# Unpacking of the 4-bit weight codes: how the packed words are loaded into SBUF and how the Vector engine extracts the two nibbles

A Trainium2 kernel in raw Bass, reviewed for correctness before it was run.

## The reference

~~~python
import numpy as np
import jax
import jax.numpy as jnp
def _softmax(x, axis=-1):
    return jax.nn.softmax(x, axis=axis)
def _gelu(x):
    return jax.nn.gelu(x, approximate=True)
def _silu(x):
    return jax.nn.silu(x)
def _sigmoid(x):
    return jax.nn.sigmoid(x)
def _layernorm(x, axis=-1, eps=1e-05):
    m = jnp.mean(x, axis=axis, keepdims=True)
    v = jnp.var(x, axis=axis, keepdims=True)
    return (x - m) / jnp.sqrt(v + eps)
def _scatter_add(tgt, idx, src, axis=0):
    return tgt.at[idx].add(src)
def _segment_sum(src, seg, n):
    return jax.ops.segment_sum(src, seg, n)
kernel_name = 'mk_macaron_d1_jaxref_r8_4b6b0a'
def setup_inputs(seed: int=0):
    np.random.seed(seed)
    _w = jnp.asarray
    def _L0_attn_setup():
        import jax, jax.numpy as jnp
        import numpy as np
        import math
        D_MODEL = 256
        NUM_HEAD = 16
        HEAD_DIM = D_MODEL // NUM_HEAD
        def _trunc_normal(key, shape, std):
            return jax.random.truncated_normal(key, -3.0, 3.0, shape, dtype=jnp.float32) * std
        key = jax.random.key(seed)
        kx, kp, ko = jax.random.split(key, 3)
        b, s = (4, 256)
        x = jax.random.normal(kx, (b, s, D_MODEL), dtype=jnp.float32)
        sigma_p = math.sqrt(2.0 / (D_MODEL + 3 * D_MODEL))
        w_project = _trunc_normal(kp, (3 * D_MODEL, D_MODEL), sigma_p)
        sigma_o = math.sqrt(2.0 / (D_MODEL + D_MODEL))
        w_out = _trunc_normal(ko, (D_MODEL, D_MODEL), sigma_o)
        return {'x': x, 'w_project': w_project, 'w_out': w_out}
    _L0_attn_in = _L0_attn_setup()
    def _L0_ffn_setup():
        import jax, jax.numpy as jnp
        import numpy as np
        BLOCK_SIZE = 32
        HIDDEN_SIZE = 256
        MLP_DIM = 2048
        NVFP4_LUT = jnp.array([0.0, 0.5, 1.0, 1.5, 2.0, 3.0, 4.0, 6.0, 0.0, -0.5, -1.0, -1.5, -2.0, -3.0, -4.0, -6.0], dtype=jnp.float32)
        def dequant_nvfp4(W_packed, scales, block=BLOCK_SIZE):
            N = W_packed.shape[0]
            low = W_packed & 15
            high = W_packed >> 4 & 15
            idx = jnp.stack([low, high], axis=-1).reshape(N, -1)
            vals = NVFP4_LUT[idx]
            K = vals.shape[1]
            vals = vals.reshape(N, K // block, block) * scales[:, :, None]
            return vals.reshape(N, K)
        key = jax.random.key(seed)
        ks = jax.random.split(key, 7)
        x = jax.random.normal(ks[0], (4, 32, HIDDEN_SIZE), dtype=jnp.float32)
        gate_W_packed = jax.random.randint(ks[1], (MLP_DIM, HIDDEN_SIZE // 2), 0, 32, dtype=jnp.int32)
        gate_scales = jax.random.uniform(ks[2], (MLP_DIM, HIDDEN_SIZE // BLOCK_SIZE), dtype=jnp.float32) * 0.1 + 0.001
        up_W_packed = jax.random.randint(ks[3], (MLP_DIM, HIDDEN_SIZE // 2), 0, 32, dtype=jnp.int32)
        up_scales = jax.random.uniform(ks[4], (MLP_DIM, HIDDEN_SIZE // BLOCK_SIZE), dtype=jnp.float32) * 0.1 + 0.001
        down_W_packed = jax.random.randint(ks[5], (HIDDEN_SIZE, MLP_DIM // 2), 0, 32, dtype=jnp.int32)
        down_scales = jax.random.uniform(ks[6], (HIDDEN_SIZE, MLP_DIM // BLOCK_SIZE), dtype=jnp.float32) * 0.1 + 0.001
        return {'x': x, 'gate_W_packed': gate_W_packed, 'gate_scales': gate_scales, 'up_W_packed': up_W_packed, 'up_scales': up_scales, 'down_W_packed': down_W_packed, 'down_scales': down_scales}
    _L0_ffn_in = _L0_ffn_setup()
    _d = {'L0_attn_x': _L0_attn_in['x'], 'L0_attn_w_project': _L0_attn_in['w_project'], 'L0_attn_w_out': _L0_attn_in['w_out'], 'L0_ffn_gate_W_packed': _L0_ffn_in['gate_W_packed'], 'L0_ffn_gate_scales': _L0_ffn_in['gate_scales'], 'L0_ffn_up_W_packed': _L0_ffn_in['up_W_packed'], 'L0_ffn_up_scales': _L0_ffn_in['up_scales'], 'L0_ffn_down_W_packed': _L0_ffn_in['down_W_packed'], 'L0_ffn_down_scales': _L0_ffn_in['down_scales']}
    _x0 = _d['L0_attn_x']
    _d['L0_attn_x'] = jax.random.normal(jax.random.fold_in(jax.random.key(seed), 1), (1, 2048, 256), dtype=_x0.dtype)
    del _x0
    return _d
def reference(L0_attn_x, L0_attn_w_project, L0_attn_w_out, L0_ffn_gate_W_packed, L0_ffn_gate_scales, L0_ffn_up_W_packed, L0_ffn_up_scales, L0_ffn_down_W_packed, L0_ffn_down_scales):
    def _L0_attn_ref(x, w_project, w_out):
        import jax, jax.numpy as jnp
        import numpy as np
        import math
        D_MODEL = 256
        NUM_HEAD = 16
        HEAD_DIM = D_MODEL // NUM_HEAD
        def _trunc_normal(key, shape, std):
            return jax.random.truncated_normal(key, -3.0, 3.0, shape, dtype=jnp.float32) * std
        b, s, d = x.shape
        qkv = jnp.einsum('bsd,od->bso', x, w_project)
        qkv = qkv.reshape(b, s, 3, NUM_HEAD, HEAD_DIM)
        qkv = jnp.transpose(qkv, (2, 0, 3, 1, 4))
        q, k, v = (qkv[0], qkv[1], qkv[2])
        att = jnp.einsum('bhqd,bhkd->bhqk', q, k) / math.sqrt(HEAD_DIM)
        causal = jnp.triu(jnp.ones((s, s), dtype=bool), k=1)
        att = jnp.where(causal[None, None, :, :], jnp.float32(-1000000000.0), att)
        att = jax.nn.softmax(att, axis=-1)
        out = jnp.einsum('bhqk,bhkd->bhqd', att, v)
        out = jnp.transpose(out, (0, 2, 1, 3)).reshape(b, s, d)
        return jnp.einsum('bsd,od->bso', out, w_out)
    def _L0_ffn_ref(x, gate_W_packed, gate_scales, up_W_packed, up_scales, down_W_packed, down_scales):
        import jax, jax.numpy as jnp
        import numpy as np
        BLOCK_SIZE = 32
        HIDDEN_SIZE = 256
        MLP_DIM = 2048
        NVFP4_LUT = jnp.array([0.0, 0.5, 1.0, 1.5, 2.0, 3.0, 4.0, 6.0, 0.0, -0.5, -1.0, -1.5, -2.0, -3.0, -4.0, -6.0], dtype=jnp.float32)
        def dequant_nvfp4(W_packed, scales, block=BLOCK_SIZE):
            N = W_packed.shape[0]
            low = W_packed & 15
            high = W_packed >> 4 & 15
            idx = jnp.stack([low, high], axis=-1).reshape(N, -1)
            vals = NVFP4_LUT[idx]
            K = vals.shape[1]
            vals = vals.reshape(N, K // block, block) * scales[:, :, None]
            return vals.reshape(N, K)
        B, S, H = x.shape
        xt = x.reshape(B * S, H)
        Wg = dequant_nvfp4(gate_W_packed, gate_scales)
        Wu = dequant_nvfp4(up_W_packed, up_scales)
        Wd = dequant_nvfp4(down_W_packed, down_scales)
        gate = jnp.einsum('th,nh->tn', xt, Wg)
        up = jnp.einsum('th,nh->tn', xt, Wu)
        gelu = jnp.tanh(0.7978845608028654 * (gate + 0.044715 * gate ** 3)) * gate * 0.5 + gate * 0.5
        inter = gelu * up
        out = jnp.einsum('tn,hn->th', inter, Wd)
        return out.reshape(B, S, H)
    x = L0_attn_x
    x = x + 0.5 * _L0_ffn_ref(_layernorm(x, axis=-1), L0_ffn_gate_W_packed, L0_ffn_gate_scales, L0_ffn_up_W_packed, L0_ffn_up_scales, L0_ffn_down_W_packed, L0_ffn_down_scales)
    x = x + _L0_attn_ref(_layernorm(x, axis=-1), L0_attn_w_project, L0_attn_w_out)
    x = x + 0.5 * _L0_ffn_ref(_layernorm(x, axis=-1), L0_ffn_gate_W_packed, L0_ffn_gate_scales, L0_ffn_up_W_packed, L0_ffn_up_scales, L0_ffn_down_W_packed, L0_ffn_down_scales)
    return x
_drawn_inputs = setup_inputs
def setup_inputs(seed=0):
    import zlib
    import numpy as np
    out = dict(_drawn_inputs(seed))
    spreads = {}
    factors = {'L0_attn_w_project': 4.753, 'L0_attn_w_out': 4.92}
    for name, (base, spread) in spreads.items():
        noise = np.random.default_rng([zlib.crc32(name.encode()), seed]).standard_normal(out[name].shape)
        drawn = base * np.exp(spread * noise) if base else spread * noise
        out[name] = jnp.asarray(drawn.astype(out[name].dtype))
    for name, factor in factors.items():
        out[name] = (out[name] * factor).astype(out[name].dtype)
    return out
~~~

## The kernel before

This version passed the check below.

Parts that the change does not touch are left out, as marked.

~~~python
import concourse.bass as bass
from concourse import mybir
from contextlib import ExitStack
def macaron_block(nc, x, w_project, w_out, gate_packed, gate_scales, up_packed, up_scales,
                  down_packed, down_scales, out):
    f32, f16, i32 = mybir.dt.float32, mybir.dt.float16, mybir.dt.int32
    ALU, ACT, AX = mybir.AluOpType, mybir.ActivationFunctionType, mybir.AxisListType
    P = 128
    T, D = x.shape[1], x.shape[2]
    F = gate_packed.shape[0]
    BLK = D // gate_scales.shape[1]
    HEADS, HD = 16, D // 16
    TT = T // P
    CT = 512
    NCH = T // CT
    TPC = CT // P
    NT = F // P
    KT = D // P
    NJ = NT // 2
    EPS = 1e-5
    GH = 4
    NG = HEADS // GH
    NPAIR = HEADS // 2
    BIG = 30000.0
    MSCALE = 256.0
    MSCALE_PAIR = 0x5C005C00
    EXP_SCALE = float(HD) ** -0.5
    X_POW, W_POW, P_POW, V_POW = 11, 12, 14, 6
    I_POW = -8
    FP4_POW = 14
    ctx = ExitStack()
    with ctx:
        def sb(name, shape, dt):
            return ctx.enter_context(nc.sbuf_tensor(name, shape, dt))
        def sem(name):
            return ctx.enter_context(nc.semaphore(name))
        xres = sb("xres", [P, TT * D], f32)
        xT = [sb(f"xT{k}", [P, 2, KT, CT], f16) for k in range(2)]
        wg = sb("wg", [P, 2, KT, F], f16)
        wu = sb("wu", [P, 2, KT, F], f16)
        wd = sb("wd", [P, NT, 2 * D], f16)
        wp = sb("wp", [P, 2, KT, 3 * D], f16)
        wo = sb("wo", [P, KT, 2 * D], f16)
        v1 = sb("v1", [P, TT, HEADS, HD + 1], f32)
        ident = sb("ident", [P, P], f32)
        big_id = sb("big_id", [P, P // 2], f16)
        tri_a = sb("tri_a", [P, 2, P], f16)
        tri_b = sb("tri_b", [P, 2, P], f16)
        sg = sb("sg", [P, NT, D // BLK], f32)
        su = sb("su", [P, NT, D // BLK], f32)
        sd = sb("sd", [P, KT, F // BLK], f32)
        amax = sb("amax", [P, 5], f32)
        amax_top = sb("amax_top", [P, 1], f32)
# ... lines 54 to 71 left out
        recip = su[:, 4:8, :].rearrange("p a b -> p (a b)").rearrange("p (r k) -> p r k", r=2)
        m_split = sb("m_split", [P, 2, 2, 2, 8], f16)
        m_rows = sd[0:32, :, :].rearrange("r k b -> r (k b)").bitcast(f16).rearrange("r (g q) -> r g q", g=2)
        ident16 = sb("ident16", [P, P], f16)
        oT = sb("oT", [P, NG, CT], f32)
        qreg = [sb(f"qreg{k}", [P, NPAIR, CT], f16) for k in range(2)]
        kreg = sb("kreg", [P, NPAIR, T], f16)
        inter = sb("inter", [P, 2, NT, CT], f16)
        wreg = sb("wreg", [P, 8, CT], f32)
        p_ring = inter[:, :, :, :].rearrange("p s n t -> p (s n t)").bitcast(f32)\
            .rearrange("p (k a q) -> p k a q", k=8, a=2)
        att = inter[:, 1, 14:16, :].rearrange("p n t -> p (n t)").bitcast(f32).rearrange("p (r d) -> p r d", r=2)
        attT = inter[:, 0, 14:16, :].rearrange("p n t -> p (n t)")\
            .rearrange("p (r s k q) -> p r s k q", r=2, s=2, k=KT)
        kflat = kreg[:, :, :].rearrange("p a t -> p (a t)").bitcast(i32)
        gate_nat, up_nat, down_nat = (kflat[:, k * 2048:(k + 1) * 2048] for k in range(3))
        proj_nat = kflat[:, 6144:6144 + 1536].bitcast(f32)
        out_nat = kflat[:, 7680:8192].bitcast(f32)
        code_pair = [[oT[:, 2 * k + m, :].bitcast(i32) for m in range(2)] for k in range(2)]
        v_flat = v1[:, :, :, :].rearrange("p a h e -> p (a h e)")
        vals = [v_flat[:, 1024 * k:1024 * (k + 1)] for k in range(4)]
        gelu_ring = wreg[:, 0:3, :]
        prod_ring = wreg[:, 3:6, :]
        yn = wreg[:, 6:8, :].rearrange("p a b -> p (a b)").rearrange("p (n d) -> p n d", d=D)
        qk_flat = oT[:, :, :].bitcast(f16).rearrange("p a b -> p (a b)").rearrange("p (s m t) -> p s m t", s=2, m=4)
        qk_dram = nc.dram_tensor("qk_split", [2, 4, P, T], f16, kind="Internal").ap()
        ps = ctx.enter_context(nc.psum_tensor("ps", [P, 8 * 512], f32))
        def bank(b, n=512, at=0):
            return ps[:, 512 * b + at:512 * b + at + n]
        s_scales, s_down_in = sem("scales_in"), sem("down_packed_in")
        s_packed = [[sem(f"{m}_packed_in{q}") for q in range(4)] for m in ("gate", "up")]
        s_proj_in, s_out_in = sem("proj_in"), sem("w_out_in")
        s_x = [sem(f"x_in{k}") for k in range(NCH)]
# ... lines 105 to 107 left out
        s_pool = sem("pool_step")
        s_dve = sem("dve_step")
        s_amax, s_amax_rows = sem("amax"), sem("amax_in_rows")
        s_amax_diag, s_amax_all = sem("amax_on_diagonal"), sem("amax_on_all_partitions")
# ... lines 112 to 132 left out
        NPIECE = 4
# ... lines 134 to 136 left out
        W_BANKS = 3
        GROUP_AT = (0, 0, 1, 1, 3, 4, 6, 6, 11, 12, 13, 13, 16, 18, 18, 21, 22, 24, 26, 26, 28, 29, 29, 31, 31, 31)
        DECODE_AT = (0, 0, 1, 3, 6, 10, 13, 14, 20, 23)
        OTHER_AT = {10: ("statistics", 0), 12: ("statistics", 1), 14: ("statistics", 2), 16: ("statistics", 3),
# ... lines 141 to 156 left out
        NGRP = NG * NCH
        MAIN = [("ffn", 1), ("ffn", 2), ("attention", 0), ("ffn", 3), ("attention", 1), ("ffn", 4), ("attention", 2),
                ("ffn", 5), ("attention", 3), ("ffn", 6), ("ffn", 7)]
        JOBS = [(0, "x"), (1, "x"), (0, "ffn"), (2, "x"), (1, "ffn"), (3, "x"), (2, "ffn"), (0, "attention"),
                (3, "ffn"), (1, "attention"), (2, "attention"), (3, "attention")]
        INPUT_JOB = [0, 1, 3, 5, 7, 9, 10, 11]
        SLOTTED = ("max", "rows", "o", "split", "project", "transpose", "qk", "v")
# ... lines 164 to 166 left out
        def the_order():
# ... lines 168 to 173 left out
            LAG = 0.35
            FFN_UNITS = 36
# ... lines 176 to 180 left out
            COST = {"rows": (0.1, 0.35), "o": (0.25, 1.0), "split": (0.3, 1.15), "project": (0.8, 1.2),
# ... lines 182 to 239 left out
            def fill_ffn():
                done = 0
                while done < 2:
                    for queue in (chain, project_in, todo):
                        if queue and start_of(queue[-1]) <= pe + 0.05 and (queue[-1][0] != "max" or dve <= pe + 2.0):
                            done += queue[-1][0] not in ("negate", "statistics", "rows")
                            put(queue.pop())
                            break
                    else:
                        return
            def ffn(cc):
# ... lines 251 to 253 left out
                act += 1.3
                job = INPUT_JOB[cc + 1] if cc + 1 < 2 * NCH else None
                asked = job is None
                if cc <= NCH:
                    project_in[:] = [("v", cc - 1, None), ("qk", cc - 1, 1), ("qk", cc - 1, 0), ("transpose", 2 * cc, None),
                                     ("statistics", 2 * cc, None)]
                for n in range(NT):
                    for kind in ("gate", "up"):
                        b = n % 2 + (0 if kind == "gate" else 2)
                        ready = (gelu_end if kind == "gate" else prod_end).get((cc, n - 2), bank_end[b])
                        run("full", 1.3, max(ready, end["transpose", INPUT_JOB[cc]]))
                        order.append((kind, cc, n, None))
                        if kind == "gate":
                            act = gelu_end[cc, n] = max(act, pe + LAG, inter_end.get((cc, n - 3), 0.0)) + 0.69
# ... lines 268 to 276 left out
                    if not asked and n >= 6 and not chain and len(project_in) < 4:
                        put(("statistics", job, None))
                        asked = True
                while project_in:
                    put(project_in.pop())
                act = max(act, prod_end[cc, NT - 1]) + 0.62
                pool = inter_end[cc, NT - 1] = max(pool, act) + 1.15
                if job is not None:
                    if not asked:
                        put(("statistics", job, None))
                    put(("transpose", job, None))
                for m in range(TPC):
                    for k in range(4):
                        ready = inter_end[cc, 4 * k + 3] if m == 0 else 0.0
                        run("full", 1.3, max(ready, gelu_end[cc, 14 + m] if m < 2 else prod_end[cc, 12 + m]))
                        order.append(("down", cc, (m, k), None))
                        if k == 3:
                            dve = bank_end[m] = max(dve, pe + LAG) + 1.0
                        fill_ffn()
            def pv():
# ... lines 297 to 300 left out
                run("columns", 0.03 + 4 * w / 2400, ready)
                order.append(("pv", pv_next, last, None))
                if last:
                    act = end["copy", n] = pv_in_bank = max(act, pe + LAG) + 0.62
# ... lines 305 to 329 left out
            def attention(c):
# ... lines 331 to 334 left out
                for n in range(NG * c, NG * c + NG):
# ... lines 336 to 339 left out
                    for t in range(first_step[n], last_step):
                        j = steps[t][3]
                        w = CT - max(0, P * (j - TPC * c))
                        for hp in range(2):
                            b = 2 * hp
                            run("rows", 0.03 + w / 2400 + 0.07 * (j >= TPC * c), max(bank_end[b], bank_end[b + 1]))
                            act = bank_end[b] = bank_end[b + 1] = max(act, pe + LAG) + 0.18 + 2 * w / 1207
                            exp_end.append(act)
                            order.append(("scores", t, hp, None))
                            if hp == 1 and pv_next < t:
                                pv()
                            credit = fill_attention(bank_end[2 - b], credit + pace(n, (t, hp)))
                while pv_next < last_step:
                    pv()
                for kind, q in (("o", 0), ("o", 1), ("split", 0), ("o", 2), ("split", 1), ("project", 0), ("o", 3),
                                ("split", 2), ("project", 1), ("split", 3), ("project", 2), ("project", 3)):
                    chain.append((kind, TPC * c + q, None))
                chain.reverse()
            for kind, k in MAIN:
                (ffn if kind == "ffn" else attention)(k)
            return order
        order = the_order()
        slots = [(kind, n, u, at) for kind, n, u, at in order if kind in SLOTTED]
        written = {(kind, n): k + 1 for k, (kind, n, _, _) in enumerate(slots) if kind != "max"}
        def in_two(kind, at):
            return kind == "max" and at not in ((4, 5), (6, 7))
        freed_at, place, reads, latest = [], {}, 0, {}
        for kind, n, u, at in slots:
            freed_at.append(max(latest.get(b, 0) for b in at))
            for k, b in enumerate(at):
                latest[b] = reads + (k + 1 if in_two(kind, at) else 1)
            reads += 2 if in_two(kind, at) else 1
            if kind != "max":
                place[kind, n] = reads
        before, seen = [], {"pairs": 0, "groups": 0, "downs": TPC, "slots": 0, "low": 0, "projected": 0}
        for kind, n, u, at in order:
            before.append(dict(seen))
            if kind == "scores":
                seen["pairs"] += 1
            elif kind == "pv" and u:
                seen["groups"] += 1
            elif kind == "down" and u[1] == 3:
                seen["downs"] += 1
            elif kind in SLOTTED:
                seen["slots"] += 1
                if 4 in at:
                    seen["low"] = sum(2 if in_two(x[0], x[3]) else 1 for x in slots[:seen["slots"]])
                if kind == "project":
                    seen["projected"] = seen["slots"]
        def load_packed(queue, m, q):
            dst, src = ((gate_nat, gate_packed), (up_nat, up_packed))[m]
            queue.dma_start(dst[:, 512 * q:512 * q + 512],
                            src.rearrange("(q p r) c -> q p (r c)", p=P, r=TPC)[q]).then_inc(s_packed[m][q], 16)
        def load_scales(queue, dst, src):
            queue.dma_start(dst[:, :, :].rearrange("p (q r) b -> p q (r b)", r=TPC),
                            src.rearrange("(q p r) b -> p q (r b)", p=P, r=TPC)).then_inc(s_scales, 16)
        def load_x(queue, c, tiles, landed):
            queue.dma_start(xres[:, TPC * D * c + D * tiles.start:TPC * D * c + D * tiles.stop]
                            .rearrange("p (n d) -> p n d", d=D),
                            x[0, CT * c + P * tiles.start:CT * c + P * tiles.stop, :]
                            .rearrange("(n p) d -> p n d", p=P)).then_inc(landed, 16)
        ones_row = half_sum[0:3, 0, 0:P]
        @block.sync
        def _(sp):
            load_scales(sp, sg, gate_scales)
            load_packed(sp, 0, 0)
            load_x(sp, 0, slice(2, TPC), s_x_back)
            for q in range(1, NPIECE):
                load_packed(sp, 0, q)
            sp.dma_start(down_nat.rearrange("p (k c) -> p k c", k=KT),
                         down_packed.rearrange("(k p) c -> p k c", p=P)).then_inc(s_down_in, 16)
            sp.dma_start(proj_nat.rearrange("p (m d) -> p m d", d=D),
                         w_project.rearrange("(m p) d -> p m d", p=P)).then_inc(s_proj_in, 16)
            sp.dma_start(out_nat.rearrange("p (m d) -> p m d", d=D),
                         w_out.rearrange("(m p) d -> p m d", p=P)).then_inc(s_out_in, 16)
            for k in range(1, NCH):
                load_x(sp, k, slice(0, TPC), s_x[k])
            def stack_source(c, m0, half, part):
                return qk_dram[part, m0:m0 + 2, :, CT * c:CT * (c + 1)]\
                    .rearrange("m (p a d) t -> a d (m p) t", a=2, d=HD)[half]
            def spread(c):
                cols = slice(CT * c, CT * (c + 1))
                sp.wait_ge(s_slot_read, place["qk", c])
                sp.dma_start(qk_dram[:, :, :, cols].rearrange("s m p t -> p s m t"), qk_flat).then_inc(s_qk_out, 16)
                if c == 0:
                    sp.wait_ge(s_ones, 6)
                sp.wait_ge(s_qk_out, 16 * (c + 1))
                for half in range(2):
                    for row in range(3):
                        r = 64 * half + HD * row
                        sp.dma_start(kreg[r:r + HD, :, cols],
                                     stack_source(c, 2, half, (0, 0, 1)[row])).then_inc(s_kstack[c], 16)
                if c >= 2:
                    sp.wait_ge(s_score, 2 * first_step[NG * (c - 1)])
                for half in range(2):
                    for row in range(3):
                        r = 64 * half + HD * row
                        sp.dma_start(qreg[c % 2][r:r + HD, :, :],
                                     stack_source(c, 0, half, (0, 1, 0)[row])).then_inc(s_qstack[c], 16)
            def load_maxima(n):
                c, g = n // NG, n % NG
                sp.wait_ge(s_slot_read, place["rows", n])
                for a in range(2):
                    r = 64 * a + 3 * HD
                    dst = qreg[c % 2][r:r + 2, 2 * g:2 * g + 2, :].rearrange("r a t -> r (a t)")
                    sp.dma_start(dst.rearrange("r (k q) -> r k q", q=P),
                                 m_rows[16 * a:16 * a + 16, n % 2, :]).then_inc(s_mdma[n % 2], 16)
            def store(c):
                sp.wait_ge(s_resid, 1 + TPC * (NCH + c + 1))
                sp.dma_start(out[0, CT * c:CT * (c + 1), :].rearrange("(n p) d -> p n d", p=P),
                             xres[:, TPC * D * c:TPC * D * (c + 1)].rearrange("p (n d) -> p n d", d=D))\
                  .then_inc(s_store, 16)
            for kind, n, u, at in order:
                if kind == "v":
                    spread(n)
                elif kind == "rows":
                    load_maxima(n)
                elif kind == "down" and n >= NCH and u == (TPC - 1, 3):
                    store(n - NCH)
            sp.wait_ge(s_store, 16 * NCH)
        def normalise(pool, own, job, chunk):
            pool.wait_ge(s_stats, job + 1)
            own(pool.tensor_scalar(neg_mean[:, :], mv[:, :, 0], -1.0, None, ALU.mult))
            own(pool.tensor_scalar(rstd[:, :], mv[:, :, 1], EPS, 2.0 ** (-2 * X_POW), ALU.add, ALU.mult))
            own(pool.tensor_tensor(rstd[:, :], rstd[:, :], minus_half[:, :], ALU.pow))
            if not job:
                pool.sem_inc(s_rstd, 1)
# ... lines 467 to 476 left out
        def _(pool):
            step = [0]
            def own(ins):
                ins.then_inc(s_pool, 1)
                step[0] += 1
                pool.wait_ge(s_pool, step[0])
            own(pool.memset(ones_row, 1.0))
            own(pool.memset(ident[:, :], 0.0))
            pool.affine_select(out=ident[:, :], in_=ident[:, :], compare_op=ALU.not_equal, fill=1.0,
                               base=0, pattern=[[-1, P]], channel_multiplier=1).then_inc(s_const, 1)
            own(pool.memset(minus_half[:, :], -0.5))
            own(pool.memset(ident16[:, :], 0.0))
            own(pool.affine_select(out=ident16[:, :], in_=ident16[:, :], compare_op=ALU.not_equal, fill=1.0,
                                   base=0, pattern=[[-1, P]], channel_multiplier=1))
            pool.wait_ge(s_scales, 48)
            def decoded(n):
                m, q = pieces[n]
                pool.wait_ge(s_code, n + 1)
                if n >= 4:
                    pool.wait_ge(s_wt, 2 * (n - 4) + 2)
                rows = 4 if m < 2 else KT
                codes = [c.bitcast(f16).rearrange("p (r j two) -> p r j two", r=rows, two=2)[:, :, :, 1]
                         for c in code_pair[n % 2]]
                scales = (sg[:, 4 * q:4 * q + 4, :], su[:, 4 * q:4 * q + 4, :], sd[:, :, 16 * q:16 * q + 16])[m]
                for k in range(2):
                    dst = vals[n % 4].rearrange("p (r k j) -> p r k j", r=rows, k=2)[:, :, k, :]\
                        .rearrange("p r (b e) -> p r b e", e=BLK // 2)
                    last = pool.tensor_tensor(
                        dst, codes[k].rearrange("p r (b e) -> p r b e", e=BLK // 2),
                        scales.unsqueeze(3).to_broadcast(list(dst.shape)), ALU.mult)
                last.then_inc(s_vals, 1)
            decoded(0)
            normalise(pool, own, 0, 0)
            decoded(1)
            for kind, n in first:
# ... lines 512 to 517 left out
                elif kind == "normalise":
                    normalise(pool, own, n, JOBS[n][0])
            pool.wait_ge(s_wt, len(groups))
            H = P // 2
            v_half, k_quarter = TT * HEADS * (HD + 1) // 2, NPAIR * T // 2 // 4
            def constants(k):
                if k < 2:
                    pool.memset(v_flat[:, v_half * k:v_half * k + v_half], 1.0).then_inc(s_ones, 1)
                elif k < 6:
                    pool.memset(kflat[:, k_quarter * (k - 2):k_quarter * (k - 1)], MSCALE_PAIR).then_inc(s_ones, 1)
                    if k == 5:
                        pool.memset(tri_a[:, :, :], -BIG)
                        pool.memset(tri_b[:, :, :], -BIG)
                        own(pool.memset(big_id[:, :], 0.0))
                elif k < 8:
                    a = k - 6
# ... lines 534 to 544 left out
            for (kind, n, u, at), had in zip(order, before):
                if kind == "statistics":
                    normalise(pool, own, n, JOBS[n][0])
                elif kind == "up":
                    k = n * NT + u
# ... lines 550 to 558 left out
        def group_banks(k):
            kind, j = groups[k]
            src = w_bank(k).rearrange("p (k n) -> p k n", k=KT)
            if kind in ("gate", "up", "proj"):
                w = {"gate": wg, "up": wu, "proj": wp}[kind]
                return src, [w[:, s, :, 256 * j:256 * j + 256] for s in range(2)]
            w, a = (wd, 2 * j) if kind == "down" else (wo, 0)
            return src, [w[:, a:a + 2, D * s:D * s + D] for s in range(2)]
        MATRIX = ("gate", "up", "down", "proj", "out")
        def factor(k):
# ... lines 569 to 572 left out
        HALF = CT // 2
        XT_BANKS = [bank(6 + h).rearrange("p (k t) -> p k t", k=KT) for h in range(2)]
# ... lines 575 to 583 left out
        def _(act):
# ... lines 585 to 592 left out
            def weights_high(k):
                src, (high, _) = group_banks(k)
                act.wait_ge(s_wt, k + 1)
                act.wait_ge(s_scaled, 1 if groups[k][0] in MATRIX[:3] else 2)
                act.activation(high, src, ACT.Copy, scale=factor(k)).then_inc(s_wh, 1)
            def x_high_half(half):
                act.activation(xT[0][:, 0, :, HALF * half:HALF * half + HALF], XT_BANKS[half], ACT.Copy)\
                   .then_inc(s_xh if half else s_xh_first, 1)
            def first_chunk():
                for kind, n in first:
                    if kind == "gate":
# ... lines 604 to 607 left out
                        if n >= 2:
                            high(0, n - 2)
                    elif kind == "weights":
                        weights_high(n)
                high(0, NT - 2)
                high(0, NT - 1)
                act.wait_ge(s_xt, 2)
                x_high_half(0)
                x_high_half(1)
            def high(cc, n, projected=0):
                k = cc * NT + n
                act.wait_ge(s_prod, k + 2)
# ... lines 620 to 632 left out
            for (kind, n, u, at), had in zip(order, before):
# ... lines 634 to 647 left out
                elif kind == "gate":
# ... lines 649 to 653 left out
                    if u:
                        high(n, u - 1, had["projected"])
                elif kind == "up" and u == NT - 1:
                    high(n, u, had["projected"])
                elif kind == "transpose":
                    act.wait_ge(s_slot, slot + 1)
                    act.activation(xT[JOBS[n][1] == "ffn"][:, 0, :, :],
                                   ps[:, 512 * at[0]:512 * at[0] + 1024].rearrange("p (k t) -> p k t", k=KT),
                                   ACT.Copy).then_inc(s_xh, 1)
                elif kind == "qk":
# ... lines 664 to 667 left out
                    act.wait_ge(s_slot, slot + 1)
                    act.activation(qk_flat[:, 0, 2 * u:2 * u + 2, :],
                                   ps[:, 512 * at[0]:512 * at[0] + 1024].rearrange("p (m t) -> p m t", m=2),
                                   ACT.Copy, scale=s_qk[:, 0:1]).then_inc(s_qkh, 1)
                slot += kind in SLOTTED
        @block.vector
        def _(dve):
            step = [0]
            def own(ins):
                ins.then_inc(s_dve, 1)
                step[0] += 1
                dve.wait_ge(s_dve, step[0])
            dve.sem_inc(s_prod, 1)
            dve.sem_inc(s_resid, 1)
            dve.wait_ge(s_scales, 48)
            for k, s in enumerate((sg, su, sd)):
                last = dve.tensor_reduce(amax[:, k:k + 1], s[:, :, :].rearrange("p a b -> p (a b)"), AX.X,
                                         ALU.max, apply_absolute_value=True)
            last.then_inc(s_amax, 1)
            def statistics(chunk, n):
                dve.bn_stats(stats[:, n, :], xres[:, bass.ds(chunk * (TPC * D) + n * D, D)]).then_inc(s_dve, 1)
            def aggregate():
                for n in range(TPC):
                    last = dve.bn_aggr(mv[:, n, :], stats[:, n, :])
                last.then_inc(s_stats, 1)
            def weights_low(k):
                src, (high, low) = group_banks(k)
                dve.wait_ge(s_wh, k + 1)
                dve.scalar_tensor_tensor(out=low, in0=src, scalar=factor(k), in1=high, op0=ALU.mult,
                                         op1=ALU.subtract).then_inc(s_wl, 1)
            def decode(n):
                m, q = pieces[n]
                if m < 2:
                    dve.wait_ge(s_packed[m][q], 16)
                elif q == 0:
                    dve.wait_ge(s_down_in, 16)
                nat = (gate_nat, up_nat, down_nat)[m]
                if m < 2:
                    w = nat[:, 512 * q:512 * q + 512]
                else:
                    w = nat.rearrange("p (k c) -> p k c", k=KT)[:, :, 256 * q:256 * q + 256]
                def like(t):
                    return t if m < 2 else t.rearrange("p (k c) -> p k c", k=KT)
                if n >= 2:
                    dve.wait_ge(s_vals, n - 1)
                for k in range(2):
                    dve.tensor_scalar(like(code_pair[n % 2][k]), w, 28 - 4 * k, 3, ALU.logical_shift_left,
                                      ALU.arith_shift_right).then_inc(s_dve, 1)
                for k in range(2):
                    step[0] += 1
                    dve.wait_ge(s_dve, step[0])
                    c = code_pair[n % 2][k]
                    last = dve.tensor_scalar(c, c, -0x72000000, None, ALU.bitwise_and)
                last.then_inc(s_code, 1)
            def amax_on_diagonal(turn, count):
                dve.wait_ge(s_amax_rows, turn)
                own(dve.tensor_reduce(amax_top[0:count, :], bank(7, P)[0:count, :], AX.X, ALU.max))
                dve.tensor_tensor(amax_diag[0:count, 0:count], ident[0:count, 0:count],
                                  amax_top[0:count, 0:1].to_broadcast([count, count]), ALU.mult)\
                   .then_inc(s_amax_diag, 1)
            def powers(turn, cols, power):
                dve.wait_ge(s_amax_all, turn)
                r, i = pow_r[:, cols], pow_i[:, cols]
                own(dve.tensor_scalar(r, bank(7, cols.stop - cols.start, P), 2.0 ** -60, None, ALU.max))
                own(dve.tensor_scalar(r.bitcast(i32), r.bitcast(i32), 0x7F800000, None, ALU.bitwise_and))
                own(dve.tensor_scalar(i.bitcast(i32), r.bitcast(i32), -1.0, float(254 << 23), ALU.mult, ALU.add))
                own(dve.tensor_scalar(mul_w[:, cols], i, 2.0 ** power, None, ALU.mult))
            decode(0)
            dve.wait_ge(s_const, 1)
            amax_on_diagonal(1, 3)
            dve.wait_ge(s_x[0], 16)
            for n in range(TPC):
                if n == 2:
                    dve.wait_ge(s_x_back, 16)
                statistics(0, n)
            step[0] += TPC
            dve.wait_ge(s_dve, step[0])
            aggregate()
            powers(1, slice(0, 3), W_POW + FP4_POW)
            dve.sem_inc(s_scaled, 1)
            dve.wait_ge(s_rstd, 1)
            for n in range(TPC):
                dve.tensor_scalar(yn[:, n, :], xres[:, D * n:D * n + D], neg_mean[:, n:n + 1],
                                  rstd[:, n:n + 1], ALU.add, ALU.mult).then_inc(s_yn_first if n < TPC - 1 else s_yn, 1)
            dve.tensor_scalar(kappa[:, :], pow_i[:, 0:1], 2.0 ** (I_POW - X_POW - W_POW), None, ALU.mult)
            dve.tensor_scalar(gelu_in[:, :], pow_r[:, 0:1], 2.0 ** (-X_POW - W_POW), None, ALU.mult)
            def x_low_half(half):
                t = slice(HALF * half, HALF * half + HALF)
                last = dve.tensor_tensor(xT[0][:, 1, :, t], XT_BANKS[half], xT[0][:, 0, :, t], ALU.subtract)
                if half:
                    last.then_inc(s_xl, 1)
            weights_low(0)
            dve.wait_ge(s_xh_first, 1)
            x_low_half(0)
            dve.wait_ge(s_xh, 1)
            x_low_half(1)
            decode(1)
            weights_low(1)
            own(dve.tensor_scalar(tmp1[:, :], pow_r[:, 0:1], pow_r[:, 1:2], 0.5 * 2.0 ** (-I_POW - W_POW),
                                  ALU.mult, ALU.mult))
            own(dve.tensor_scalar(s_down[:, :], tmp1[:, :], pow_r[:, 2:3], None, ALU.mult))
            def projections_amax():
                dve.wait_ge(s_proj_in, 16)
# ... lines 771 to 774 left out
            def projections_powers():
                powers(2, slice(3, 5), P_POW)
                dve.tensor_scalar(s_qk[:, :], pow_r[:, 3:4], 2.0 ** (-X_POW - P_POW), None, ALU.mult)
                dve.tensor_scalar(s_out[:, :], pow_r[:, 3:4], pow_r[:, 4:5], 2.0 ** (-V_POW - P_POW),
                                  ALU.mult, ALU.mult).then_inc(s_scaled, 1)
# ... lines 780 to 787 left out
            def residual(cc, n):
                k, row = cc * TPC + n, D * (TPC * (cc % NCH) + n)
                dve.wait_ge(s_down_done, k + 2)
                dst = xres[:, row:row + D]
                dve.scalar_tensor_tensor(out=half_sum[:, n % 2, :], in0=down_bank(n)[:, D:2 * D],
                                         scalar=s_down[:, 0:1], in1=dst, op0=ALU.mult, op1=ALU.add).then_inc(s_half, 1)
                dve.wait_ge(s_half, k + 1)
                dve.scalar_tensor_tensor(out=dst, in0=down_bank(n)[:, 0:D], scalar=s_down[:, 0:1],
                                         in1=half_sum[:, n % 2, :], op0=ALU.mult, op1=ALU.add).then_inc(s_resid, 1)
            def first_chunk():
                for kind, n in first:
# ... lines 799 to 804 left out
                    elif kind == "statistics":
# ... lines 806 to 808 left out
                        statistics(1, n)
                        step[0] += 1
                        if n == TPC - 1:
                            dve.wait_ge(s_dve, step[0])
                            aggregate()
                    elif kind == "widest":
# ... lines 815 to 830 left out
            def maxima(kind, n, unit, at, had):
                c, r = n // NG, n % 2
                if kind == "statistics":
# ... lines 834 to 839 left out
                    for k in range(TPC):
                        statistics(chunk, k)
                    step[0] += TPC
                    dve.wait_ge(s_dve, step[0])
                    aggregate()
                    return
                if kind == "negate":
                    dve.wait_ge(s_slot_read, read[0])
                    m = m_part[:, r, 0, :]
                    if c:
                        m = m_all[:, r, :]
                        own(dve.tensor_reduce(m, m_part[:, r, 0:c + 1, :].rearrange("p j k -> p k j"), AX.X, ALU.max))
                    m = m.rearrange("p (a k) -> p a k", a=2)
                    own(dve.tensor_scalar(m_split[:, r, :, 0, :], m, -1.0 / MSCALE, None, ALU.mult))
                    dve.scalar_tensor_tensor(out=m_split[:, r, :, 1, :], in0=m, scalar=-1.0 / MSCALE,
                                             in1=m_split[:, r, :, 0, :], op0=ALU.mult,
# ... lines 856 to 860 left out
                if kind == "o":
                    o = bank(at[0]).rearrange("p (h e) -> p h e", e=32)
                    own(dve.reciprocal(recip[:, r, :], o[:, :, HD]))
                    dve.tensor_tensor(att[:, r, :].rearrange("p (h e) -> p h e", e=HD), o[:, :, 0:HD],
                                      recip[:, r, :].unsqueeze(2).to_broadcast([P, HEADS, HD]), ALU.mult)\
                       .then_inc(s_slot_read, 1)
                elif kind == "split":
                    src = bank(at[0], D).rearrange("p (k t) -> p k t", k=KT)
                    own(dve.tensor_copy(attT[:, r, 0, :, :], src))
                    dve.tensor_tensor(attT[:, r, 1, :, :], src, attT[:, r, 0, :, :], ALU.subtract)\
                       .then_inc(s_slot_read, 1)
                elif kind == "project":
                    dst = xres[:, D * n:D * n + D]
                    dve.wait_ge(s_resid, 1 + had["downs"])
                    own(dve.scalar_tensor_tensor(out=half_sum[:, r, :], in0=bank(at[0], D, D), scalar=s_out[:, 0:1],
# ... lines 876 to 890 left out
                elif kind == "v":
# ... lines 892 to 894 left out
                    dve.tensor_scalar(heads, ps[:, 512 * at[0]:512 * at[0] + 1024].rearrange("p (k e) -> p k e", e=HD),
                                      2.0 ** (V_POW - X_POW - P_POW), None, ALU.mult).then_inc(s_slot_read, 1)
                elif kind == "rows":
                    if n >= 2:
# ... lines 899 to 921 left out
        def _(pe):
# ... lines 923 to 953 left out
            def transpose_x(n):
# ... lines 955 to 957 left out
                return last
            def three_passes(dst, w, cols, buf=0):
                for kt in range(KT):
                    pe.matmul(dst, w[:, 0, kt, cols], xT[buf][:, 0, kt, :], start=(kt == 0), stop=False)
# ... lines 962 to 1040 left out
            def planned(kind, n, unit, at, had):
# ... lines 1042 to 1100 left out
                slot[0] += 1
            def masked(dst, tri):
                for u in range(2):
                    for a in range(2):
# ... lines 1105 to 1125 left out
            def weighted_values(t, had):
                n, c, g, j = steps[t]
                q0 = max(0, P * (j - TPC * c))
                if j == 0:
                    if n:
                        pe.wait_ge(s_o, n)
                    pe.wait_ge(s_slot_read, had["low"])
                    pe.wait_ge(s_slot_read, place["v", c])
                for h in range(GH):
# ... lines 1135 to 1157 left out
_INS = ["L0_attn_x", "L0_attn_w_project", "L0_attn_w_out", "L0_ffn_gate_W_packed", "L0_ffn_gate_scales",
        "L0_ffn_up_W_packed", "L0_ffn_up_scales", "L0_ffn_down_W_packed", "L0_ffn_down_scales"]
def kernel(**inputs):
# ... lines 1161 to 1166 left out
    for name in _INS:
        a = _np.ascontiguousarray(inputs[name])
        arrays[f"in_{name}"] = a
        args.append(nc.dram_tensor(f"in_{name}", a.shape, _mybir.dt.from_np(a.dtype), kind="ExternalInput").ap())
    shape = inputs["L0_attn_x"].shape
    args.append(nc.dram_tensor("out_x", shape, _mybir.dt.float32, kind="ExternalOutput").ap())
# ... lines 1173 to 1176 left out
~~~

## The change

The packed weights hold one byte of codes per int32 word, and the decode needs each nibble at the top of a 32-bit lane. The loads now copy the words as bytes, displaced by three, so that the useful byte of each word lands in the top byte of its SBUF word. The high nibble then needs only one Vector instruction, an arithmetic shift right fused with the mask, and the low nibble keeps its shift pair followed by the mask. That is three Vector instructions per decoded piece in place of four.

~~~diff
--- before.py
+++ after.py
@@ -2,9 +2,9 @@
 from concourse import mybir
 from contextlib import ExitStack
 def macaron_block(nc, x, w_project, w_out, gate_packed, gate_scales, up_packed, up_scales,
                   down_packed, down_scales, out):
-    f32, f16, i32 = mybir.dt.float32, mybir.dt.float16, mybir.dt.int32
+    f32, f16, i32, u8 = mybir.dt.float32, mybir.dt.float16, mybir.dt.int32, mybir.dt.uint8
     ALU, ACT, AX = mybir.AluOpType, mybir.ActivationFunctionType, mybir.AxisListType
     P = 128
     T, D = x.shape[1], x.shape[2]
     F = gate_packed.shape[0]
@@ -387,10 +387,11 @@
                 if kind == "project":
                     seen["projected"] = seen["slots"]
         def load_packed(queue, m, q):
             dst, src = ((gate_nat, gate_packed), (up_nat, up_packed))[m]
-            queue.dma_start(dst[:, 512 * q:512 * q + 512],
-                            src.rearrange("(q p r) c -> q p (r c)", p=P, r=TPC)[q]).then_inc(s_packed[m][q], 16)
+            queue.dma_start(dst[:, 512 * q:512 * q + 512].bitcast(u8)[:, 3:2048],
+                            src.rearrange("(q p r) c -> q p (r c)", p=P, r=TPC)[q].bitcast(u8)[:, 0:2045])\
+                 .then_inc(s_packed[m][q], 16)
         def load_scales(queue, dst, src):
             queue.dma_start(dst[:, :, :].rearrange("p (q r) b -> p q (r b)", r=TPC),
                             src.rearrange("(q p r) b -> p q (r b)", p=P, r=TPC)).then_inc(s_scales, 16)
         def load_x(queue, c, tiles, landed):
@@ -405,10 +406,11 @@
             load_packed(sp, 0, 0)
             load_x(sp, 0, slice(2, TPC), s_x_back)
             for q in range(1, NPIECE):
                 load_packed(sp, 0, q)
-            sp.dma_start(down_nat.rearrange("p (k c) -> p k c", k=KT),
-                         down_packed.rearrange("(k p) c -> p k c", p=P)).then_inc(s_down_in, 16)
+            sp.dma_start(down_nat.rearrange("p (k c) -> p k c", k=KT).bitcast(u8)[:, :, 3:4096],
+                         down_packed.rearrange("(k p) c -> p k c", p=P).bitcast(u8)[:, :, 0:4093])\
+              .then_inc(s_down_in, 16)
             sp.dma_start(proj_nat.rearrange("p (m d) -> p m d", d=D),
                          w_project.rearrange("(m p) d -> p m d", p=P)).then_inc(s_proj_in, 16)
             sp.dma_start(out_nat.rearrange("p (m d) -> p m d", d=D),
                          w_out.rearrange("(m p) d -> p m d", p=P)).then_inc(s_out_in, 16)
@@ -709,16 +711,14 @@
                 def like(t):
                     return t if m < 2 else t.rearrange("p (k c) -> p k c", k=KT)
                 if n >= 2:
                     dve.wait_ge(s_vals, n - 1)
-                for k in range(2):
-                    dve.tensor_scalar(like(code_pair[n % 2][k]), w, 28 - 4 * k, 3, ALU.logical_shift_left,
-                                      ALU.arith_shift_right).then_inc(s_dve, 1)
-                for k in range(2):
-                    step[0] += 1
-                    dve.wait_ge(s_dve, step[0])
-                    c = code_pair[n % 2][k]
-                    last = dve.tensor_scalar(c, c, -0x72000000, None, ALU.bitwise_and)
+                low, high = code_pair[n % 2]
+                own(dve.tensor_scalar(like(low), w, 4, 3, ALU.logical_shift_left, ALU.arith_shift_right))
+                dve.tensor_scalar(low, low, -0x72000000, None, ALU.bitwise_and).then_inc(s_dve, 1)
+                last = dve.tensor_scalar(like(high), w, 3, -0x72000000, ALU.arith_shift_right, ALU.bitwise_and)
+                step[0] += 1
+                dve.wait_ge(s_dve, step[0])
                 last.then_inc(s_code, 1)
             def amax_on_diagonal(turn, count):
                 dve.wait_ge(s_amax_rows, turn)
                 own(dve.tensor_reduce(amax_top[0:count, :], bank(7, P)[0:count, :], AX.X, ALU.max))
~~~

## The check

The check is the build for the chip, then a run in the instruction-level simulator with its race detector on. The run must end, and the outputs must be finite and agree with the reference within bounds. The ways it can end:

A. it passes
B. a data race: two accesses to the same memory (SBUF, PSUM or DRAM) that nothing orders, a PSUM bank conflict among them
C. a semaphore race: a wait that different increments can meet, or an increment or clear that is not ordered with a wait and can change what the wait sees
D. deadlock or hang: instructions wait on each other for ever, whether the build finds the cycle, the simulator stops, or the run times out
E. NaN or inf turns up in an output or on the way
F. wrong values: finite, but they differ from the reference by more than the check allows
G. a read of memory that was never written or still holds another tile's data, or an access out of bounds
H. the build refuses the kernel: no space, an operand or instruction that the hardware rules do not allow, or a check of the builder such as low-precision accumulation
I. the chip stops the program with an error

## The review, before the run

**Layout.** Destination byte `j+3` takes source byte `j`. SBUF word i is therefore `w[i] << 24 | w[i-1] >> 8`. The inputs come from `randint(..., 0, 32)`, so `w[i-1] >> 8` is 0 and the word is `w << 24`.

The byte counts agree. A gate or up piece has 512 words, which is 2048 bytes, and `3:2048` and `0:2045` are both 2045. A down row has 1024 words, and `3:4096` and `0:4093` are both 4093. The three source bytes dropped at the end are the zero upper part of the last word.

**Bits.** For the low nibble, the old `w<<28` then `>>3` becomes `(w<<24)<<4` then `>>3`, the same word. For the high nibble, the old `w<<24` then `>>3` becomes `word>>3`, also the same. The mask -0x72000000 is 0x8E000000, which keeps bits 31 and 27 to 25. In the high path the low nibble falls on bits 24 to 21 and is masked off.

**Bytes never written (least trusted place).** Bytes 0 to 2 of the first word of each gate or up piece, and of each down row, have no writer before `decode` reads them as int32. Decode comes first, and the `MSCALE_PAIR` memsets of `kflat` come only after `pool.wait_ge(s_wt, len(groups))`. These bytes therefore hold the simulator's fill.

- In the low path bit 23 moves to bit 24. In the high path it moves to bit 20.
- Both lie under the mask's lowest bit, 25, so any fill gives the right code.
- The first reader sees int32, where a NaN pattern is an ordinary integer. The float16 view that Pool takes is of masked output only.
- A failure needs a checker that flags never-written SBUF bytes themselves, rather than NaN in a float operand.

**Semaphores.**
- `s_dve`: the old code made two increments and added 2 to `step`. Now `own(...)` gives one, and the AND on `low` with `step[0] += 1` gives the other. Every later wait value is unchanged.
- `s_code`: there is still one increment per piece, on the last Vector instruction. `last.then_inc(s_code, 1)` is written after a wait but attaches to the `high` instruction. Pool reads `low` and `high` after it. The AND on `low` is the earlier instruction of the same in-order engine, and the passing version relied on the same order for its first AND.
- `s_packed[m][q]` and `s_down_in`: still one DMA and one increment of 16 each.

**Hazards.**
- The in-place AND on `low` follows its shift through the wait inside `own`, so the same-engine read after write is covered.
- Reuse of `code_pair[n % 2]` is still guarded by `dve.wait_ge(s_vals, n - 1)`.
- `high` reads only `w`, which the DMA wait covers.
- The pieces' byte ranges are disjoint. Down ends at word 6144, where `proj_nat` begins.

**Build rules.**
- The Trainium skill's SBUF page lets a 1-byte operand start at any address, so offset 3 is legal.
- Both sides are uint8, so the queue does no cast.
- The last dim is contiguous, with runs of 2045 and 4093 bytes. The outermost dim is still 128 partitions, and descriptors per engine stay far below the limit in the skill's DMA page.
- `arith_shift_right` was already paired with a logical shift. Pairing it with `bitwise_and` stays in raw-bit operations.
- The mask was already accepted as an immediate, though in the first scalar position.
- `like(high)` matches `w` for down pieces as [P, 2, 256].

**Numerics.** The codes are bit-identical to before, so everything downstream is unchanged. No cross-engine wait was added, so no new cycle can form.

Chances: A 78%, B 2%, C 1%, D 1%, E 2%, F 3%, G 7%, H 5%, I 1%.
Forecast: A

## The result

The version read memory that it had not written, or went out of bounds.

~~~text
RuntimeError: Attempt to read data for sbuf tensor kreg (id: 45) accessed memory that's partially uninitialized
~~~

## The repair

A later version passed the same check. Against the failing version:

~~~diff
--- before.py
+++ after.py
@@ -382,40 +382,46 @@
                 seen["downs"] += 1
             elif kind in SLOTTED:
                 seen["slots"] += 1
                 if 4 in at:
                     seen["low"] = sum(2 if in_two(x[0], x[3]) else 1 for x in slots[:seen["slots"]])
                 if kind == "project":
                     seen["projected"] = seen["slots"]
         def load_packed(queue, m, q):
             dst, src = ((gate_nat, gate_packed), (up_nat, up_packed))[m]
-            queue.dma_start(dst[:, 512 * q:512 * q + 512].bitcast(u8)[:, 3:2048],
-                            src.rearrange("(q p r) c -> q p (r c)", p=P, r=TPC)[q].bitcast(u8)[:, 0:2045])\
-                 .then_inc(s_packed[m][q], 16)
+            load_low_bytes_on_top(queue, dst[:, 512 * q:512 * q + 512], src, q, s_packed[m][q])
+        def load_low_bytes_on_top(queue, dst, src, q, landed):
+            row = 4 * dst.shape[1]
+            to, flat = dst.bitcast(u8), src.rearrange("n c -> (n c)").bitcast(u8)
+            if q:
+                queue.dma_start(to, flat[P * row * q - 3:P * row * (q + 1) - 3].rearrange("(p b) -> p b", b=row))                     .then_inc(landed, 16)
+                return
+            queue.dma_start(to[1:P, :], flat[row - 3:P * row - 3].rearrange("(p b) -> p b", b=row))                 .then_inc(landed, 16)
+            queue.wait_ge(s_pool, 1)
+            queue.dma_start(to[0:1, 3:row], flat[0:row - 3].rearrange("(p b) -> p b", p=1)).then_inc(landed, 16)
         def load_scales(queue, dst, src):
             queue.dma_start(dst[:, :, :].rearrange("p (q r) b -> p q (r b)", r=TPC),
                             src.rearrange("(q p r) b -> p q (r b)", p=P, r=TPC)).then_inc(s_scales, 16)
         def load_x(queue, c, tiles, landed):
             queue.dma_start(xres[:, TPC * D * c + D * tiles.start:TPC * D * c + D * tiles.stop]
                             .rearrange("p (n d) -> p n d", d=D),
                             x[0, CT * c + P * tiles.start:CT * c + P * tiles.stop, :]
                             .rearrange("(n p) d -> p n d", p=P)).then_inc(landed, 16)
         ones_row = half_sum[0:3, 0, 0:P]
         @block.sync
         def _(sp):
             load_scales(sp, sg, gate_scales)
             load_packed(sp, 0, 0)
             load_x(sp, 0, slice(2, TPC), s_x_back)
             for q in range(1, NPIECE):
                 load_packed(sp, 0, q)
-            sp.dma_start(down_nat.rearrange("p (k c) -> p k c", k=KT).bitcast(u8)[:, :, 3:4096],
-                         down_packed.rearrange("(k p) c -> p k c", p=P).bitcast(u8)[:, :, 0:4093])\
-              .then_inc(s_down_in, 16)
+            for k in range(KT):
+                load_low_bytes_on_top(sp, down_nat[:, 1024 * k:1024 * k + 1024], down_packed, k, s_down_in)
             sp.dma_start(proj_nat.rearrange("p (m d) -> p m d", d=D),
                          w_project.rearrange("(m p) d -> p m d", p=P)).then_inc(s_proj_in, 16)
             sp.dma_start(out_nat.rearrange("p (m d) -> p m d", d=D),
                          w_out.rearrange("(m p) d -> p m d", p=P)).then_inc(s_out_in, 16)
             for k in range(1, NCH):
                 load_x(sp, k, slice(0, TPC), s_x[k])
             def stack_source(c, m0, half, part):
                 return qk_dram[part, m0:m0 + 2, :, CT * c:CT * (c + 1)]\
                     .rearrange("m (p a d) t -> a d (m p) t", a=2, d=HD)[half]
@@ -476,18 +482,19 @@
                                           neg_mean[:, n:n + 1], rstd[:, n:n + 1], ALU.add, ALU.mult)
             last.then_inc(s_yn, 1)
         @block.gpsimd
         def _(pool):
             step = [0]
             def own(ins):
                 ins.then_inc(s_pool, 1)
                 step[0] += 1
                 pool.wait_ge(s_pool, step[0])
+            own(pool.memset(kflat[0:1, 0:6144].rearrange("p (m c) -> p m c", m=3)[:, :, 0:1], 0))
             own(pool.memset(ones_row, 1.0))
             own(pool.memset(ident[:, :], 0.0))
             pool.affine_select(out=ident[:, :], in_=ident[:, :], compare_op=ALU.not_equal, fill=1.0,
                                base=0, pattern=[[-1, P]], channel_multiplier=1).then_inc(s_const, 1)
             own(pool.memset(minus_half[:, :], -0.5))
             own(pool.memset(ident16[:, :], 0.0))
             own(pool.affine_select(out=ident16[:, :], in_=ident16[:, :], compare_op=ALU.not_equal, fill=1.0,
                                    base=0, pattern=[[-1, P]], channel_multiplier=1))
             pool.wait_ge(s_scales, 48)
@@ -694,21 +701,21 @@
                 last.then_inc(s_stats, 1)
             def weights_low(k):
                 src, (high, low) = group_banks(k)
                 dve.wait_ge(s_wh, k + 1)
                 dve.scalar_tensor_tensor(out=low, in0=src, scalar=factor(k), in1=high, op0=ALU.mult,
                                          op1=ALU.subtract).then_inc(s_wl, 1)
             def decode(n):
                 m, q = pieces[n]
                 if m < 2:
-                    dve.wait_ge(s_packed[m][q], 16)
+                    dve.wait_ge(s_packed[m][q], 16 if q else 32)
                 elif q == 0:
-                    dve.wait_ge(s_down_in, 16)
+                    dve.wait_ge(s_down_in, 48)
                 nat = (gate_nat, up_nat, down_nat)[m]
                 if m < 2:
                     w = nat[:, 512 * q:512 * q + 512]
                 else:
                     w = nat.rearrange("p (k c) -> p k c", k=KT)[:, :, 256 * q:256 * q + 256]
                 def like(t):
                     return t if m < 2 else t.rearrange("p (k c) -> p k c", k=KT)
                 if n >= 2:
                     dve.wait_ge(s_vals, n - 1)
~~~

## Which parts matter

Each of these was run through the same check:

- only the part of the repair at lines 391 to 393 (from `queue.dma_start(dst[:, 512 * q:512 * q + 512].bitcast(u8)[:, 3:2048],`) of the failing version: failed with a semaphore race ("SemaphoreRace: DVE (I-2797) waits for semaphore $102 gate_packed_in0 >= 16, which can be met by SP (I-53) (incremented it to 16) and also by SP (I-55) (incremented it to 32): on hardware the wait may pass after either.")
- only the part of the repair at lines 485 to 485 (from `own(pool.memset(ones_row, 1.0))`) of the failing version: failed with a data race ("RaceCondition: Single-core race (core 0) / WRITE(kreg) without proper synchronization with prior op WRITE(kreg) which is Pool instruction #5, but this WRITE is only synchronized with Pool instructions through #4. The current op is SDMA packets on HWDGE queue of SP (qSPDynamicHW) engines 0,1,2,3,4,5,6,7,8,9,10,11,12,13,14,15 (#1 on engine 0). / Prior Instruction I-186 :  PL Memset out=[dt.int32@kreg_set:[[8192, 1], [2048, 3]]] mode=Const constant=0  update:S[pool_step]++1")
- only the part of the repair at lines 703 to 705 (from `dve.wait_ge(s_packed[m][q], 16)`) of the failing version: deadlocked ("DeadlockException: Deadlock detected! / simulate(): machine quiescent with 48 timeline(s) still parked — deadlock: /   core 0 I-203: parked on SemWait { wait: SyncWait { sync_type: semaphore, id: 128, ant_name: Some("codes_decoded"), wait_mode: sem_ge_imm, wait_value: Some(1), wait_reg: None }, receive_overhead_ns: 35 }")
- the repair without its part at lines 410 to 412 (from `sp.dma_start(down_nat.rearrange("p (k c) -> p k c", k=KT).bitcast(u8)[`) of the failing version: deadlocked ("DeadlockException: Deadlock detected! / simulate(): machine quiescent with 18 timeline(s) still parked — deadlock: /   core 0 I-255: parked on SemWait { wait: SyncWait { sync_type: semaphore, id: 128, ant_name: Some("codes_decoded"), wait_mode: sem_ge_imm, wait_value: Some(9), wait_reg: None }, receive_overhead_ns: 8 }")
- the repair without its part at lines 485 to 485 (from `own(pool.memset(ones_row, 1.0))`) of the failing version: read memory that it had not written, or went out of bounds, as before
- the repair without its part at lines 703 to 705 (from `dve.wait_ge(s_packed[m][q], 16)`) of the failing version: failed with a semaphore race ("SemaphoreRace: DVE (I-2802) waits for semaphore $102 gate_packed_in0 >= 16, which can be met by SP (I-53) (incremented it to 16) and also by SP (I-55) (incremented it to 32): on hardware the wait may pass after either.")

## Why

**The fault.** The new loads leave bytes that the decode then reads. In `load_packed` the destination is `.bitcast(u8)[:, 3:2048]`, so a 512-word piece receives 2045 of its 2048 bytes. The down load writes `[:, :, 3:4096]`, which is 4093 of 4096 bytes per row. Bytes 0 to 2 of the first word of each gate or up piece and of each down row get no data. Over eight pieces and two down rows that is 30 bytes in each partition of `kreg`.

`decode` reads whole words. For gate and up it takes `w = nat[:, 512 * q:512 * q + 512]`, and `own(dve.tensor_scalar(like(low), w, 4, 3, ...))` consumes it as int32. The waits before it are all met, because they count DMA completions and not bytes. The other writers printed for those words come later than the decode: the `MSCALE_PAIR` memsets, which Pool reaches after `pool.wait_ge(s_wt, len(groups))`, and the `kreg` DMAs in `spread`, which for `c == 0` first wait for those memsets through `s_ones`. The simulator therefore refuses the read as "partially uninitialized". The message names `kreg` but no instruction. By code order the first candidate is the low-nibble shift of `decode(0)`.

**The repair.** The loads now take the source as one flat run of bytes, displaced by three across row boundaries.
- For `q > 0`, `flat[P * row * q - 3:P * row * (q + 1) - 3]` fills every byte. The first three bytes of a row are the upper bytes of the preceding source word, which are zero for values below 32.
- For `q == 0`, partitions 1 to 127 are filled in the same way. Partition 0 has no preceding word, so its DMA still starts at byte 3.
- The Pool memset writes zero to words 0, 2048 and 4096 of partition 0, the starts of gate, up and down. `queue.wait_ge(s_pool, 1)` orders it before the partition-0 DMA, which rewrites byte 3 of the same word.
- The first piece now has two DMAs, so its wait becomes 32. Down has three (two for `k` = 0, one for `k` = 1), so its wait becomes 48.

**What the runs decide.**
- Without the memset, the original error returns, although only nine bytes of one partition should then lack a writer. The check therefore sees missing bytes inside a word of which only one byte is written.
- The memset alone is a data race: the old DMA writes byte 3 of those words with no wait on Pool.
- The new gate and up loads alone, or the repair without the new wait values, give a semaphore race. The wait for 16 on `gate_packed_in0` can be met by either of two DMAs.
- With the new wait values alone, Vector's `decode(0)` stands at its packed-data wait before it reaches `last.then_inc(s_code, 1)`. Pool's `decoded(0)` stands at `pool.wait_ge(s_code, n + 1)`. Pool waits for Vector, which waits for 32 where 16 arrive. That `pieces[0]` is a `q == 0` piece is inferred, since its definition is left out.
- Without the new down load, `s_down_in` gets 16 against 48. Pool parks at code 9, which fits eight gate and up pieces followed by the first down piece.

The shift and mask instructions are the same in the passing version, so their arithmetic was not the fault. The wait values and the `s_pool` wait serve the split loads and do not themselves write missing bytes.

**Cure or silence.** The repair really writes every byte that is read. It changes no decoded value: the highest undefined bit, 23, lands on bit 24 or bit 20, below the mask's lowest bit 25.

**Not settled.** No run isolates the down bytes, because omitting that part deadlocks first. The lines that call the up loads are left out.

## On a chip

By the code, probably no harm: the stale bits reach at most bit 24 and the mask `-0x72000000` clears them, so the codes would be right whatever SBUF held. This rests on the code's arithmetic; no chip run is shown, so on this evidence only the checker objects.

## The review in hindsight

The review found the place and named it the least trusted: bytes 0 to 2 "have no writer before `decode` reads them as int32". It then forecast A and gave G 7%.

The step that went wrong is "The first reader sees int32, where a NaN pattern is an ordinary integer", together with "any fill gives the right code". Both are true of the values. They were taken as an answer to a different question, whether the read itself is allowed. The review assumed that a never-written byte matters only through the value it carries.

It even wrote the deciding condition, "A failure needs a checker that flags never-written SBUF bytes themselves", and set it aside as unlikely. The code already settled the coverage: `[:, 3:2048]` is written and `512 * q:512 * q + 512` is read, 2045 bytes against 2048. No printed line in between fills the gap, and the masks act only after the read.

The layout, mask and semaphore arguments hold. The repair leaves the decode arithmetic as it was, and that version passed.

## What to carry to other kernels

When a load is displaced or narrowed, compare the bytes written with the bytes read, per row and per partition. A mask after the read does not excuse the read: nine missing bytes in one partition still failed here.

When an edge is filled by a second writer, order it against the DMA that shares its word, and recount every wait on a semaphore that gained a DMA. Apart from the run without the memset, the partial repairs above failed on these points, with a data race, semaphore races and deadlocks.
